# A change to a kernel

A Trainium2 kernel in raw Bass. Each change is traced through the code before it is run; then its result is given, and at the end why.

## The inputs

From the reference program:

~~~python
kernel_name = 'mk_macaron_d1_jaxref_r8_326379'
_drawn_inputs = setup_inputs
def setup_inputs(seed: int=0):
    np.random.seed(seed)
    _w = jnp.asarray
    def _L0_attn_setup():
        import jax, jax.numpy as jnp
        import numpy as np
        H = 16
        G = 4
        MAX_POS = 128
        key = jax.random.key(seed)
        ks = jax.random.split(key, 6)
        B, T, D = (8, 128, 128)
        hd = D // H
        s = 0.02
        return {'x': jax.random.normal(ks[0], (B, T, D), jnp.float32), 'Wq': jax.random.normal(ks[1], (D, D), jnp.float32) * s, 'Wk': jax.random.normal(ks[2], (hd * G, D), jnp.float32) * s, 'Wv': jax.random.normal(ks[3], (hd * G, D), jnp.float32) * s, 'Wo': jax.random.normal(ks[4], (D, D), jnp.float32) * s, 'E': jax.random.normal(ks[5], (2 * MAX_POS - 1, hd), jnp.float32) * s}
    _L0_attn_in = _L0_attn_setup()
    def _L0_ffn_setup():
        import jax, jax.numpy as jnp
        import numpy as np
        D_MODEL = 128
        M = 64
        INNER = 16
        key = jax.random.key(seed)
        ks = jax.random.split(key, 9)
        def init(k, shape, fan_in):
            bound = 1.0 / np.sqrt(fan_in)
            return jax.random.uniform(k, shape, jnp.float32, -bound, bound)
        x = jax.random.normal(ks[0], (16, 512, D_MODEL), dtype=jnp.float32)
        Win = init(ks[1], (D_MODEL, M), D_MODEL)
        bin_ = init(ks[2], (M,), D_MODEL)
        W1 = init(ks[3], (M, INNER), 1)
        b1 = init(ks[4], (M, INNER), 1)
        W2 = init(ks[5], (M, INNER), INNER)
        b2 = init(ks[6], (M,), INNER)
        Wout = init(ks[7], (M, D_MODEL), M)
        bout = init(ks[8], (D_MODEL,), M)
        return {'x': x, 'Win': Win, 'bin_': bin_, 'W1': W1, 'b1': b1, 'W2': W2, 'b2': b2, 'Wout': Wout, 'bout': bout}
    _L0_ffn_in = _L0_ffn_setup()
    _d = {'L0_attn_x': _L0_attn_in['x'], 'L0_attn_Wq': _L0_attn_in['Wq'], 'L0_attn_Wk': _L0_attn_in['Wk'], 'L0_attn_Wv': _L0_attn_in['Wv'], 'L0_attn_Wo': _L0_attn_in['Wo'], 'L0_attn_E': _L0_attn_in['E'], 'L0_ffn_Win': _L0_ffn_in['Win'], 'L0_ffn_bin_': _L0_ffn_in['bin_'], 'L0_ffn_W1': _L0_ffn_in['W1'], 'L0_ffn_b1': _L0_ffn_in['b1'], 'L0_ffn_W2': _L0_ffn_in['W2'], 'L0_ffn_b2': _L0_ffn_in['b2'], 'L0_ffn_Wout': _L0_ffn_in['Wout'], 'L0_ffn_bout': _L0_ffn_in['bout']}
    _x0 = _d['L0_attn_x']
    _d['L0_attn_x'] = jax.random.normal(jax.random.fold_in(jax.random.key(seed), 1), (2, 1024, 128), dtype=_x0.dtype)
    del _x0
    return _d
def setup_inputs(seed=0):
    import zlib
    import numpy as np
    out = dict(_drawn_inputs(seed))
    spreads = {}
    factors = {'L0_attn_Wq': 8.0,
     'L0_attn_Wk': 8.0,
     'L0_attn_Wv': 8.0,
     'L0_attn_Wo': 8.0,
     'L0_attn_E': 8.0,
     'L0_ffn_bin_': 8.0}
    for name, (base, spread) in spreads.items():
        noise = np.random.default_rng([zlib.crc32(name.encode()), seed]).standard_normal(out[name].shape)
        drawn = base * np.exp(spread * noise) if base else spread * noise
        out[name] = jnp.asarray(drawn.astype(out[name].dtype))
    for name, factor in factors.items():
        out[name] = (out[name] * factor).astype(out[name].dtype)
    return out
~~~

## The kernel

This version passes the check below. Parts that the changes do not touch are left out, as marked.

~~~python
from contextlib import ExitStack
import concourse.bass as bass
from concourse import mybir
F32 = mybir.dt.float32
BF16 = mybir.dt.bfloat16
ALU = mybir.AluOpType
ACT = mybir.ActivationFunctionType
AX_X = mybir.AxisListType.X
P = 128
B, T, D = 2, 1024, 128
H, G, HD = 16, 4, 8
REACH = 127
NE = 2 * REACH + 1
M, INNER = 64, 16
EPS = 1e-5
NT = B * T // P
QT = T // P
UNITS = B * H // 2
SETS = 4
BANK = 512
WIN = 3 * P
QEW = 256
SLOT = P + T * QEW + P
Q_PART = (0, 0, 0, 1, 1, 2)
K_PART = (0, 1, 2, 0, 1, 0)
KS = HD * len(Q_PART)
KM = KS + 3
QD = 3 * HD + 3
HB = 64
PE_UNITS, ACT_UNITS = 8, 4
OWN_UNITS = INNER - PE_UNITS - ACT_UNITS
ACT_ORDER = (0, 8, 1, 2, 9, 3, 4, 10, 5, 6, 11, 7)
assert sorted(ACT_ORDER) == list(range(PE_UNITS + ACT_UNITS)) and OWN_UNITS == ACT_UNITS
S_LEAD = 12
M_LEAD = S_LEAD - 8
Q_LEAD = 20
SLOTS = UNITS * QT
BODY = SETS * QT
LOOP_FROM = QT
LOOPS = (SLOTS - Q_LEAD - LOOP_FROM) // BODY
LOOP_TO = LOOP_FROM + LOOPS * BODY
def wait(eng, sem, value):
    if isinstance(value, int) and value <= 0:
        return
    eng.wait_ge(sem, value)
def hold(eng, passed):
    eng.sem_inc(passed, 1)
def over_slots(eng, slot):
    for n in range(-Q_LEAD, LOOP_FROM):
        slot((0, n), n)
    with eng.Fori(0, LOOPS) as turn:
        for j in range(LOOP_FROM, LOOP_FROM + BODY):
            slot((turn, j), None)
    for n in range(LOOP_TO, SLOTS + 2):
        slot((0, n), n)
def ahead(at, lead):
    return at[0], at[1] + lead
def slot_no(at, times=1, plus=0):
    return at[0] * (BODY * times) + (at[1] * times + plus)
def unit_no(at, times=1, plus=0):
    return at[0] * (SETS * times) + (at[1] // QT * times + plus)
def key_tile(at):
    return at[1] % QT
def set_of(at):
    return at[1] // QT % SETS
def loads_of(at, loads):
    return at[0] * (16 * loads) + 16 * loads * (at[1] // BODY + 1)
def within(static, lead, count=SLOTS):
    return static is None or 0 <= static + lead < count
def macaron_attention(nc, x, w_rows, w_channels, E_t, e_masks, k_shift, b_out, out):
    with ExitStack() as ctx:
        def sb(name, shape, dt):
            return ctx.enter_context(nc.sbuf_tensor(name, shape, dt))
        def sem(name):
            return ctx.enter_context(nc.semaphore(name))
        q_parts = nc.dram_tensor("q_parts", [2 * UNITS, QD, T], BF16, kind="Internal").ap()
        k_parts = nc.dram_tensor("k_parts", [B, 2 * G, 3 * HD, T], BF16, kind="Internal").ap()
        qe_dram = nc.dram_tensor("qe_dram", [SETS * 2, SLOT], F32, kind="Internal").ap()
        ps = ctx.enter_context(nc.psum_tensor("ps", [P, 8, BANK], F32))
        MISC, OUT_BANK, T_BANK, S_BANK = 0, 1, 2, 4
# ... lines 81 to 98 left out
        bias = sb("bias", [P, SETS, 2, QT, WIN], F32)
        q_set = sb("q_set", [P, SETS, 2, T], BF16)
# ... lines 101 to 114 left out
        used = [0]
        def part(cols, dt=F32):
            words = cols if dt == F32 else cols // 2
            v = room[:, used[0]:used[0] + words]
            used[0] += words
            return v if dt == F32 else v.bitcast(dt)
        w2_diag = part(PE_UNITS * P).rearrange("p (j n) -> p j n", j=PE_UNITS)
        x_in = part(NT * D).rearrange("p (t d) -> p t d", t=NT)
# ... lines 123 to 126 left out
        hidden = part(4 * T).rearrange("p (j t) -> p j t", j=4)
        stats = part(NT * 6).rearrange("p (t s) -> p t s", t=NT)
        mean_var = part(NT * 2).rearrange("p (t s) -> p t s", t=NT)
        var_eps = part(NT)
        rstd = part(NT)
        hidden_flat = hidden.rearrange("p j t -> p (j t)")
        q_rest = x_in.rearrange("p t d -> p (t d)")
        k_rest = hidden_flat[0:2 * G * HD, 0:NT * D]
        q32 = hidden_flat[:, NT * D:2 * NT * D]
        k32 = x_biased.rearrange("p t d -> p (t d)")[0:2 * G * HD, :]
        q_split = part(3 * NT * D, BF16).rearrange("p (s t) -> p s t", s=3)
        k_split_full = part(3 * NT * D, BF16)
        k_split = k_split_full[0:2 * G * HD, :].rearrange("p (s t) -> p s t", s=3)
# ... lines 140 to 154 left out
        consts_ready = sem("consts_ready")
# ... lines 156 to 182 left out
        q_in_psum = sem("q_in_psum")
        k_in_psum = sem("k_in_psum")
        v_in_psum = sem("v_in_psum")
        q_scaled = sem("q_scaled")
        k_shifted = sem("k_shifted")
        q_split_step = sem("q_split_step")
        k_split_by_act = sem("k_split_by_act")
        k_split_by_pool = sem("k_split_by_pool")
        v_cleared = sem("v_cleared")
        v_ready = sem("v_ready")
        q_stored = sem("q_stored")
        k_stored = sem("k_stored")
        q_loaded = [sem(f"q_loaded{s}") for s in range(SETS)]
        kv_loaded = [sem(f"kv_loaded{s}") for s in range(SETS)]
        qe_in_psum = sem("qe_in_psum")
        qe_staged = sem("qe_staged")
# ... lines 199 to 225 left out
        x_dram = x.rearrange("(t p) d -> p t d", p=P)
        out_dram = out.rearrange("(t p) d -> p t d", p=P)
        Q_LOADS, KV_LOADS = 6, 7
        block = ctx.enter_context(nc.Block())
        def near_tiles(qt):
            return [kt for kt in (qt - 1, qt, qt + 1) if 0 <= kt < QT]
        @block.sync
        def _(sp):
            for c in range(2):
                sp.dma_start(x_in[:, 8 * c:8 * c + 8, :], x_dram[:, 8 * c:8 * c + 8, :]).then_inc(x_loaded[c], 16)
            sp.wait_ge(consts_ready, 2)
            sp.dma_start(qe_dram[:, 0:P], zeros[:]).then_inc(pads_written, 16)
            sp.dma_start(qe_dram[:, SLOT - P:SLOT], zeros[:]).then_inc(pads_written, 16)
# ... lines 239 to 242 left out
            def store_q(b):
                sp.wait_ge(q_split_step, 5 * b + 5)
                for i in range(3):
                    dst = q_parts[b * H:(b + 1) * H, HD * i:HD * i + HD, :]
                    sp.dma_start(dst, q_split[:, i, b * T:(b + 1) * T]).then_inc(q_stored, 16)
            def store_k(b):
                sp.wait_ge(k_split_by_act, 3 * b + 3)
                for i in range(3):
                    dst = k_parts[b, :, HD * i:HD * i + HD, :]
                    sp.dma_start(dst, k_split[:, i, b * T:(b + 1) * T]).then_inc(k_stored, 16)
            def load_q(u, s):
                wait(sp, pv_done, QT * (u - SETS) + QT)
                hold(sp, sp_passed)
                for h in range(2):
                    for i, r in enumerate((0, 3, 5)):
                        times = Q_PART.count(i)
                        end = QD if i == 2 else HD * i + HD
                        src = one(q_parts.rearrange("(u h) r t -> u h r t", h=2)[:, h, HD * i:end, :], u)
                        rows = HB * h + HD * r
                        if times > 1:
                            src = src.rearrange("(o d) t -> o d t", o=1).broadcast_to([times, HD, T])
                        sp.dma_start(q_set[rows:rows + times * (end - HD * i), s, h, :], src).then_inc(q_loaded[s], 16)
            def load_kv(uk, s):
                for h in range(2):
                    for r, n in ((0, 3), (3, 2), (5, 1)):
                        b, g = (uk // G, uk % G)
                        if isinstance(uk, int):
                            src = k_parts[b].rearrange("(v g) r t -> g r v t", g=G)[g, 0:HD * n]
                        else:
                            src = k_parts[bass.ds(b, 1)].rearrange("o (v g) r t -> (o g) r v t", g=G)
                            src = src[bass.ds(g, 1), 0:HD * n].rearrange("o r v t -> (o r) v t")
                        rows = HB * h + HD * r
                        sp.dma_start(k_set[rows:rows + HD * n, s, :, :], src).then_inc(kv_loaded[s], 16)
                v_by_unit = v_all[:].rearrange("p b g k c -> p (b g) (k c)")
                src = v_by_unit[:, uk, :] if isinstance(uk, int) else v_by_unit[:, bass.ds(uk, 1), :]
                dst = v_set[:, s, :, :].rearrange("p k c -> p (k c)")
                if not isinstance(uk, int):
                    dst = v_set[:, s:s + 1, :, :].rearrange("p s k c -> p s (k c)")
                sp.dma_start(dst, src).then_inc(kv_loaded[s], 16)
            def one(ap, u):
                if isinstance(u, int):
                    return ap[u]
                v = ap[bass.ds(u, 1)]
                if len(v.shape) == 3:
                    return v.rearrange("o a b -> (o a) b")
                return v.rearrange("o a b c -> (o a) b c")
            def store_and_skew(u, s, h):
                sp.wait_ge(qe_staged, 8 * u + 4 * h + 4)
                hold(sp, sp_passed)
                wait(sp, bias_loaded[h], 16 * u)
                hold(sp, sp_passed)
                z = 2 * s + h
                dst = qe_dram[z, P:P + T * QEW].rearrange("(t p w) -> p t w", p=P, w=QEW)
                sp.dma_start(dst, qe_stage[:, h, :, :]).then_inc(qe_stored[h], 16)
                sp.wait_ge(qe_stored[h], 16 * u + 16)
                hold(sp, sp_passed)
                wait(sp, st_ready, 4 * QT * (u - SETS + 1))
                hold(sp, sp_passed)
                src = bass.AP(qe_dram.tensor, z * SLOT + P - 1, [[QEW - 1, P], [P * QEW, QT], [1, WIN]])
                sp.dma_start(bias[:, s, h, :, :], src).then_inc(bias_loaded[h], 16)
            def max_rows(u, s):
                sp.wait_ge(max_step, 5 * u + 5)
                hold(sp, sp_passed)
                for h in range(2):
                    for i in range(3):
                        row = HB * h + KS + i
                        sp.dma_start(q_set[row:row + 1, s, h, :],
                                     neg_part[QT * h:QT * h + QT, i, :]).then_inc(max_rows_placed, 16)
            def step(i, j, static, uk):
                if within(static, 3, UNITS) and static != -2:
                    load_q(i + 3, (j + 3) % SETS)
                    load_kv(uk, (j + 3) % SETS)
                if within(static, 2, UNITS):
                    store_and_skew(i + 2, (j + 2) % SETS, 1)
                if within(static, 1, UNITS):
                    max_rows(i + 1, (j + 1) % SETS)
                if within(static, 3, UNITS):
                    store_and_skew(i + 3, (j + 3) % SETS, 0)
            sp.wait_ge(k_ones, 1)
            store_q(0)
            sp.wait_ge(q_stored, 48)
            sp.wait_ge(pads_written, 48)
            load_q(0, 0)
            store_k(0)
            sp.wait_ge(k_stored, 48)
            sp.wait_ge(v_ready, NT)
            load_kv(0, 0)
            store_and_skew(0, 0, 0)
            load_q(1, 1)
            load_kv(0, 1)
            store_q(1)
            store_k(1)
            step(-2, -2 % SETS, -2, None)
            for i in range(-1, 1):
                step(i, i % SETS, i, (i + 3) // 2)
            sp.wait_ge(q_stored, 96)
            sp.wait_ge(k_stored, 96)
            with sp.Fori(0, LOOPS) as turn:
                for j in range(SETS):
                    step(turn * SETS + (1 + j), (1 + j) % SETS, None, turn * 2 + (2 + j // 2))
            for i in range(1 + LOOPS * SETS, UNITS):
                step(i, i % SETS, i, (i + 3) // 2)
            for c in range(4):
# ... lines 346 to 349 left out
        def _(pool):
            pool.memset(ident[:], 0.0).then_inc(ident_zero, 1)
            pool.wait_ge(ident_zero, 1)
            pool.affine_select(out=ident[:], in_=ident[:], compare_op=ALU.not_equal, fill=1.0, base=0,
                               pattern=[[-1, P]], channel_multiplier=1).then_inc(ident_ready, 1)
            pool.memset(minus_half[:], -0.5).then_inc(consts_ready, 1)
            pool.memset(zeros[:], 0.0).then_inc(consts_ready, 1)
            def rstd_of(f):
                pool.wait_ge(var_ready, f + 1)
                pool.tensor_tensor(rstd, var_eps, minus_half[:], ALU.pow).then_inc(rstd_ready, 1)
            def diagonals():
                for j in range(PE_UNITS):
                    pool.tensor_scalar(w2_diag[:, j, :], ident[:], w2_c[:, j:j + 1], None, ALU.mult).then_inc(diag_ready, 1)
            def x_biased_of(src):
                bout_all = bout[:].rearrange("p (o d) -> p o d", o=1).broadcast_to([P, NT, D])
                pool.tensor_tensor(x_biased, src, bout_all, ALU.add).then_inc(x_biased_ready, 1)
            pool.wait_ge(consts_ready, 2)
            rstd_of(0)
            pool.wait_ge(channels_loaded, 16)
            pool.wait_ge(ident_ready, 1)
            diagonals()
            pool.wait_ge(bout_loaded, 16)
            pool.tensor_scalar(bout[:], bout[:], 0.5, None, ALU.mult).then_inc(bout_halved, 1)
            pool.wait_ge(bout_halved, 1)
            x_biased_of(x_in)
            pool.memset(v_all[:], 0.0).then_inc(v_cleared, 1)
            pool.wait_ge(v_cleared, 1)
            pool.memset(v_all[:, :, :, :, HD:HD + 1], 1.0).then_inc(v_cleared, 1)
            pool.memset(k_set[:], 1.0).then_inc(k_ones, 1)
            rstd_of(1)
            for b in range(B):
                cols = slice(b * T, (b + 1) * T)
                for i, (dst, src) in enumerate(((k_rest, k32), (k32, k_rest))):
                    pool.wait_ge(k_split_by_act, 3 * b + i + 1)
                    pool.tensor_tensor(dst[:, cols], src[:, cols], k_split[:, i, cols],
                                       ALU.subtract).then_inc(k_split_by_pool, 1)
            def keep_last(u, h):
                pool.wait_ge(qe_staged, 8 * u + 4 * h + 4)
                wait(pool, bias_fixing, 2 * (2 * (u - 1) + h + 1))
                hold(pool, pool_passed)
                pool.tensor_copy(q_last[:, h, :], qe_stage[:, h, :, NE - 1:NE].rearrange("p t o -> p (t o)")
                                 ).then_inc(q_last_ready, 1)
            def fix(u, s, h):
# ... lines 393 to 400 left out
                last = q_last[:, h, :].rearrange("p (t o) -> p t o", o=1).broadcast_to([P, QT, P])
                pool.tensor_tensor(right, right, last, ALU.subtract).then_inc(bias_fixing, 1)
                pool.wait_ge(bias_fixing, 2 * head + 2)
                hold(pool, pool_passed)
                pool.affine_select(out=right, in_=right, compare_op=ALU.is_ge, fill=0.0, base=-1,
                                   pattern=[[0, QT], [-1, P]], channel_multiplier=1).then_inc(bias_ready, 1)
            def step(i, j, static):
                if within(static, 2, UNITS):
                    keep_last(i + 2, 1)
                    fix(i + 2, (j + 2) % SETS, 1)
                if within(static, 3, UNITS):
                    keep_last(i + 3, 0)
                    fix(i + 3, (j + 3) % SETS, 0)
# ... lines 414 to 425 left out
        def _(act):
            def xn_t_copy(f):
                for c in (0, 2):
                    act.wait_ge(xnt_in_psum, 4 * f + c + 1)
                    act.copy(xn_t[:, c * BANK:(c + 1) * BANK], ps[:, c, :]).then_inc(xnt_by_act, 1)
            def ffn(f):
# ... lines 432 to 435 left out
                for j in ACT_ORDER:
# ... lines 437 to 440 left out
                    else:
# ... lines 442 to 444 left out
                        dst, done = hidden_dve[:, j % 2, :], h_for_dve
                    act.activation(dst, s_t, ACT.Relu, bias=b1_c[:, j:j + 1], scale=w1_c[:, j:j + 1]).then_inc(done, 1)
            act.dma_start(w_row[:], w_rows).then_inc(rows_loaded, 16)
            act.dma_start(w_chan[:], w_channels).then_inc(channels_loaded, 16)
# ... lines 449 to 457 left out
            for b in range(B):
                for c in (2 * b, 2 * b + 1):
                    act.wait_ge(q_in_psum, c + 1)
                    act.mul(q32[:, c * BANK:(c + 1) * BANK], ps[:, c, :], (1.0 / HD) ** 0.5).then_inc(q_scaled, 1)
                for c in (2 * b, 2 * b + 1):
                    act.wait_ge(k_in_psum, c + 1)
                    act.activation(k32[:, c * BANK:(c + 1) * BANK], ps[0:2 * G * HD, 4 + c, :], ACT.Identity,
                                   bias=kshift[:, 0:1]).then_inc(k_shifted, 1)
            for b in range(B):
                cols = slice(b * T, (b + 1) * T)
                for i, src in enumerate((k32, k_rest, k32)):
                    if i == 0:
                        act.wait_ge(k_shifted, 2 * b + 2)
                    else:
                        act.wait_ge(k_split_by_pool, 2 * b + i)
                    act.copy(k_split[:, i, cols], src[:, cols]).then_inc(k_split_by_act, 1)
            def stage_qe(at):
                h, pair = key_tile(at) // 4, key_tile(at) % 4
                act.wait_ge(qe_in_psum, slot_no(at, 1, 1))
                wait(act, qe_stored[h], unit_no(at, 16))
                wait(act, q_last_ready, unit_no(at, 2, h - 1))
                act.copy(qe_stage[:, h, 2 * pair:2 * pair + 2, :].rearrange("p t w -> p (t w)"),
                         ps[:, MISC, :]).then_inc(qe_staged, 1)
            def slot(at, static):
                for t in range(4):
                    if within(static, 0):
                        act.wait_ge(st_ready, slot_no(at, 4, t + 1))
                        if t == 0:
                            wait(act, pv_done, slot_no(at, 1, -1))
                        act.activation(probs[:, 4 * (at[1] % 2) + t, :], ps[:, T_BANK + t % 2, :],
                                       ACT.Exp).then_inc(exp_done, 1)
                    if t == 0 and within(static, Q_LEAD - 1):
                        stage_qe(ahead(at, Q_LEAD - 1))
            over_slots(act, slot)
            for c in (0, 2):
                act.wait_ge(at_in_psum, c + 1)
                act.copy(xn_t[:, c * BANK:(c + 1) * BANK], ps[:, c, :]).then_inc(at_by_act, 1)
            xn_t_copy(2)
            ffn(1)
        @block.vector
        def _(dve):
            dve.memset(o_recip[:], 1.0).then_inc(attn_ready, 2)
            dve.memset(q_set[:], 0.0).then_inc(q_cleared, 1)
            def layer_norm(f, src):
                for t in range(NT):
                    if f == 0 and t % QT == 0:
# ... lines 504 to 506 left out
                    if f == 2 and t % 4 == 0:
                        dve.wait_ge(x2_ready, t // 4 + 1)
                    dve.bn_stats(stats[:, t, :], src[:, t, :]).then_inc(stats_ready, 1)
                for t in range(NT):
                    dve.wait_ge(stats_ready, NT * f + t + 1)
                    dve.bn_aggr(mean_var[:, t, :], stats[:, t, :]).then_inc(mean_ready, 1)
                dve.wait_ge(mean_ready, NT * (f + 1))
                dve.tensor_scalar(var_eps, mean_var[:, :, 1:2].rearrange("p t o -> p (t o)"), EPS, None,
                                  ALU.add).then_inc(var_ready, 1)
# ... lines 516 to 565 left out
            dve.wait_ge(e_loaded, 48)
            dve.tensor_copy(e_rev[:, NE:QEW], e_rev[:, NE - 1:NE]).then_inc(e_step, 1)
            dve.wait_ge(e_step, 1)
            dve.tensor_scalar(e_rel, e_rev, e_rev[:, 0:1], None, ALU.subtract).then_inc(e_step, 1)
            dve.wait_ge(e_step, 2)
            dve.tensor_copy(e_part[:, 0, :], e_rel).then_inc(e_step, 1)
            dve.wait_ge(e_step, 3)
            dve.tensor_tensor(e_rest, e_rel, e_part[:, 0, :], ALU.subtract).then_inc(e_step, 1)
            dve.wait_ge(e_step, 4)
            dve.tensor_copy(e_part[:, 1, :], e_rest).then_inc(e_step, 1)
            dve.wait_ge(e_step, 5)
            dve.tensor_tensor(e_part[:, 2, :], e_rest, e_part[:, 1, :], ALU.subtract).then_inc(e_step, 1)
            dve.wait_ge(e_step, 6)
            dve.tensor_scalar(e_rows[:], e_part[:, 0, :], e_mask[:, 0:1], None, ALU.mult).then_inc(e_ready, 1)
            for i in (1, 2):
                dve.wait_ge(e_ready, i)
                dve.scalar_tensor_tensor(out=e_rows[:], in0=e_part[:, i, :], scalar=e_mask[:, i:i + 1], in1=e_rows[:],
                                         op0=ALU.mult, op1=ALU.add).then_inc(e_ready, 1)
            for b in range(B):
                cols = slice(b * T, (b + 1) * T)
                dve.wait_ge(q_scaled, 2 * b + 2)
                dve.tensor_copy(q_split[:, 0, cols], q32[:, cols]).then_inc(q_split_step, 1)
                dve.wait_ge(q_split_step, 5 * b + 1)
                dve.tensor_tensor(q_rest[:, cols], q32[:, cols], q_split[:, 0, cols],
                                  ALU.subtract).then_inc(q_split_step, 1)
                dve.wait_ge(q_split_step, 5 * b + 2)
                dve.tensor_copy(q_split[:, 1, cols], q_rest[:, cols]).then_inc(q_split_step, 1)
                dve.wait_ge(q_split_step, 5 * b + 3)
                dve.tensor_tensor(q32[:, cols], q_rest[:, cols], q_split[:, 1, cols],
                                  ALU.subtract).then_inc(q_split_step, 1)
                dve.wait_ge(q_split_step, 5 * b + 4)
                dve.tensor_copy(q_split[:, 2, cols], q32[:, cols]).then_inc(q_split_step, 1)
            dve.wait_ge(v_in_psum, 1)
            dve.wait_ge(v_cleared, 2)
            for t in range(NT):
                dve.tensor_copy(v_all[:, t // QT, :, t % QT, 0:HD],
                                ps[:, MISC, 32 * t:32 * t + 32].rearrange("p (g d) -> p g d", g=G)
                                ).then_inc(v_ready, 1)
            def score_max(at, which):
                s, tile = set_of(at), 2 * key_tile(at) + which
                h, qt, par = tile // QT, tile % QT, s % 2
                near = len(near_tiles(qt)) * P
                first = (near_tiles(qt)[0] - qt + 1) * P
                base = S_BANK + 2 * which
                cols = ps[:, base:base + 2, :].rearrange("p b n -> p (b n)")
                if qt == 0:
                    dve.wait_ge(bias_ready, unit_no(at, 2, h + 1))
                dve.wait_ge(scores_ready, slot_no(at, 2, which + 1))
                wait(dve, near_done, slot_no(at, 2, which - 1))
                dve.tensor_reduce(far_max[:, par, tile:tile + 1], cols[:, near:2 * BANK], AX_X,
                                  ALU.max).then_inc(far_done, 1)
                dve.tensor_tensor_reduce(score_copy[:, tile % 2, 0:near],
                                         cols[:, 0:near],
                                         bias[:, s, h, qt, first:first + near], 1.0, -3.0e38, ALU.add, ALU.max,
                                         near_max[:, par, tile:tile + 1]).then_inc(near_done, 1)
            def unit_max(at):
                par = set_of(at) % 2
                dve.wait_ge(near_done, unit_no(at, 16, 16))
                dve.wait_ge(far_done, unit_no(at, 16, 16))
                dve.tensor_tensor(row_max[:], near_max[:, par, :], far_max[:, par, :], ALU.max).then_inc(row_max_ready, 1)
            def max_parts(at):
                dve.wait_ge(max_in_psum, unit_no(at, 1, 1))
                wait(dve, max_rows_placed, unit_no(at, 96))
                dve.tensor_scalar(neg_max[:, 0, :], ps[0:2 * QT, MISC, 0:P], -1.0, None, ALU.mult).then_inc(max_step, 1)
                dve.wait_ge(max_step, unit_no(at, 5, 1))
                dve.tensor_copy(neg_part[:, 0, :], neg_max[:, 0, :]).then_inc(max_step, 1)
                dve.wait_ge(max_step, unit_no(at, 5, 2))
                dve.tensor_tensor(neg_max[:, 1, :], neg_max[:, 0, :], neg_part[:, 0, :], ALU.subtract).then_inc(max_step, 1)
                dve.wait_ge(max_step, unit_no(at, 5, 3))
                dve.tensor_copy(neg_part[:, 1, :], neg_max[:, 1, :]).then_inc(max_step, 1)
                dve.wait_ge(max_step, unit_no(at, 5, 4))
                dve.tensor_tensor(neg_part[:, 2, :], neg_max[:, 1, :], neg_part[:, 1, :], ALU.subtract).then_inc(max_step, 1)
            def copy_out(at):
                dve.wait_ge(pv_done, unit_no(at, QT, QT))
                dve.wait_ge(attn_ready, unit_no(at, 2, 2))
                dve.tensor_copy(o_raw[:], ps[:, OUT_BANK, :]).then_inc(o_copied, 1)
            def normalise(at):
                dst = [attn[:, 4 * f:4 * f + 4, bass.ds(unit_no(at, 2 * HD), 2 * HD)]
                       .rearrange("p c (h d) -> p c h d", h=2) for f in range(2)]
                dve.wait_ge(o_in_psum, unit_no(at, 1, 1))
                o = ps[:, MISC, :].rearrange("p (c h f j) -> p c h f j", c=4, h=2, f=2)
                dve.reciprocal(o_recip[:].rearrange("p c (a o) -> p c a o", o=1),
                               ps[:, MISC, :].rearrange("p (c a j) -> p c a j", c=4, a=4)[:, :, :, HD:HD + 1]
                               ).then_inc(recip_ready, 1)
                r = o_recip[:].rearrange("p c (h f o) -> p c h f o", h=2, f=2)
                dve.wait_ge(recip_ready, unit_no(at, 1, 1))
                for f in range(2):
                    dve.tensor_tensor(dst[f], o[:, :, :, f, 0:HD], r[:, :, :, f, :].broadcast_to([P, 4, 2, HD]),
                                      ALU.mult).then_inc(attn_ready, 1)
            def slot(at, static):
                if key_tile(at) == QT - M_LEAD and within(static, M_LEAD):
                    max_parts(ahead(at, M_LEAD))
                if key_tile(at) == 1 and within(static, -QT):
                    normalise(ahead(at, -QT))
                s_at = ahead(at, S_LEAD)
                if within(static, S_LEAD):
                    score_max(s_at, 0)
                if key_tile(at) == 0 and within(static, -QT):
                    copy_out(ahead(at, -QT))
                if within(static, S_LEAD):
                    score_max(s_at, 1)
                    if key_tile(s_at) == QT - 1:
                        unit_max(s_at)
            over_slots(dve, slot)
            for c in (1, 3):
                dve.wait_ge(at_in_psum, c + 1)
                dve.tensor_copy(xn_t[:, c * BANK:(c + 1) * BANK], ps[:, c, :]).then_inc(at_by_dve, 1)
            for c in range(4):
                dve.wait_ge(proj_in_psum, c + 1)
                cols = x1[:, 4 * c:4 * c + 4, :].rearrange("p t d -> p (t d)")
                dve.tensor_tensor(cols, ps[:, 4 + c, :], cols, ALU.add).then_inc(x2_ready, 1)
            layer_norm(2, x1[:])
            ffn(1, xn)
        @block.tensor
        def _(pe):
            def transposes(f):
                for c in range(4):
                    for t in range(4 * c, 4 * c + 4):
                        pe.wait_ge(xn_ready, NT * f + t + 1)
                        last = pe.transpose(ps[:, c, P * (t % 4):P * (t % 4) + P], xn[:, t, :], ident[:])
                    last.then_inc(xnt_in_psum, 1)
                pe.wait_ge(xnt_by_act, 2 * f + 2)
                pe.wait_ge(xnt_by_dve, 2 * f + 2)
            def ffn(f):
# ... lines 690 to 702 left out
                for t in range(NT):
# ... lines 704 to 706 left out
                    if t % 4 == 3:
                        last.then_inc(y_in_psum, 1)
            pe.wait_ge(ident_ready, 1)
            transposes(0)
# ... lines 711 to 715 left out
            for c in range(4):
                cols = slice(c * BANK, (c + 1) * BANK)
                pe.matmul(ps[:, c, :], wq, xn_t[:, cols], start=True, stop=True).then_inc(q_in_psum, 1)
                pe.matmul(ps[0:2 * G * HD, 4 + c, :], wk, xn_t[:, cols],
                          start=True, stop=True).then_inc(k_in_psum, 1)
            pe.wait_ge(q_scaled, 1)
            for t in range(NT):
                last = pe.matmul(ps[:, MISC, 32 * t:32 * t + 32], xn_t[:, P * t:P * t + P], wv, start=True, stop=True)
            last.then_inc(v_in_psum, 1)
            pe.wait_ge(q_scaled, 4)
            pe.wait_ge(k_shifted, 4)
            pe.wait_ge(v_ready, NT)
            pe.wait_ge(e_ready, 3)
            def qe(at):
                s, h, pair = set_of(at), key_tile(at) // 4, key_tile(at) % 4
                if key_tile(at) == 0:
                    pe.wait_ge(q_loaded[s], loads_of(at, Q_LOADS))
                wait(pe, qe_staged, slot_no(at))
                for i in range(2):
                    qt = 2 * pair + i
                    last = pe.matmul(ps[:, MISC, QEW * i:QEW * i + QEW], q_set[:, s, h, P * qt:P * qt + P],
                                     e_rows[:], start=True, stop=True)
                last.then_inc(qe_in_psum, 1)
            def scores(at, which):
                s, tile = set_of(at), 2 * key_tile(at) + which
                h, qt = tile // QT, tile % QT
                near = near_tiles(qt)
                order = near + [kt for kt in range(QT) if kt not in near]
                wait(pe, near_done, slot_no(at, 2, which - 1))
                wait(pe, far_done, slot_no(at, 2, which - 1))
                i = 0
                while i < QT:
                    n = 1
                    while (i + n < QT and order[i + n] == order[i] + n and (i + n) % 4
                           and (order[i + n] > qt) == (order[i] > qt)):
                        n += 1
                    kt = order[i]
                    last = pe.matmul(ps[:, S_BANK + 2 * which + i // 4, P * (i % 4):P * (i % 4 + n)],
                                     q_set[:, s, h, P * qt:P * qt + P],
                                     k_set[:, s, int(kt > qt), P * kt:P * (kt + n)], start=True, stop=True)
                    i += n
                last.then_inc(scores_ready, 1)
            def exponents(at, t):
                s, kt = set_of(at), key_tile(at)
# ... lines 760 to 778 left out
            def weigh(at):
                s, kt = set_of(at), key_tile(at)
                if kt == 0:
                    wait(pe, o_copied, unit_no(at))
                pe.wait_ge(exp_done, slot_no(at, 4, 4))
                for t in range(4):
                    last = pe.matmul(ps[32 * t:32 * t + 32, OUT_BANK, :], v_set[:, s, kt, :],
                                     probs[:, 4 * (at[1] % 2) + t, :], start=(kt == 0), stop=(kt == QT - 1))
                last.then_inc(pv_done, 1)
            def max_to_rows(at):
                pe.wait_ge(row_max_ready, unit_no(at, 1, 1))
                pe.transpose(ps[0:2 * QT, MISC, 0:P], row_max[:], ident[:]).then_inc(max_in_psum, 1)
            def outputs_to_rows(at):
                pe.wait_ge(o_copied, unit_no(at, 1, 1))
                for c in range(4):
                    last = pe.transpose(ps[:, MISC, P * c:P * c + P], o_raw[:, P * c:P * c + P], ident[:])
                last.then_inc(o_in_psum, 1)
            def misc_free(at, static):
                if within(static, Q_LEAD - 1):
                    pe.wait_ge(qe_staged, slot_no(at, 1, Q_LEAD))
            def slot(at, static):
                kt = key_tile(at)
                s_at = ahead(at, S_LEAD)
                if within(static, 0):
                    if kt == 0:
                        pe.wait_ge(max_rows_placed, unit_no(at, 96, 96))
                        pe.wait_ge(bias_ready, unit_no(at, 2, 2))
                    exponents(at, 0)
                    exponents(at, 1)
                if within(static, S_LEAD):
                    if key_tile(s_at) == 0:
                        pe.wait_ge(kv_loaded[set_of(s_at)], loads_of(s_at, KV_LOADS))
                    scores(s_at, 0)
                if within(static, 0):
                    exponents(at, 2)
                if kt == QT - M_LEAD and within(static, M_LEAD):
                    misc_free(at, static)
                    max_to_rows(ahead(at, M_LEAD))
                if kt == 1 and within(static, -QT):
                    misc_free(at, static)
                    outputs_to_rows(ahead(at, -QT))
                if within(static, -1):
                    weigh(ahead(at, -1))
                if within(static, 0):
                    exponents(at, 3)
                if within(static, S_LEAD):
                    scores(s_at, 1)
                if within(static, Q_LEAD):
                    if kt == QT - M_LEAD and within(static, M_LEAD):
                        pe.wait_ge(max_step, unit_no(ahead(at, M_LEAD), 5, 1))
                    if kt == 1 and within(static, -QT):
                        pe.wait_ge(attn_ready, unit_no(ahead(at, -QT), 2, 4))
                    qe(ahead(at, Q_LEAD))
            over_slots(pe, slot)
            pe.wait_ge(attn_ready, 2 * UNITS + 2)
            for c in range(4):
                for t in range(4 * c, 4 * c + 4):
                    b, qt = t // QT, t % QT
                    last = pe.transpose(ps[:, c, P * (t % 4):P * (t % 4) + P],
                                        attn[:, qt, b * D:b * D + D], ident[:])
                last.then_inc(at_in_psum, 1)
            pe.wait_ge(at_by_act, 2)
            pe.wait_ge(at_by_dve, 2)
            for t in range(NT):
                last = pe.matmul(ps[:, 4 + t // 4, P * (t % 4):P * (t % 4) + P], xn_t[:, P * t:P * t + P], wo,
                                 start=True, stop=True)
                if t % 4 == 3:
                    last.then_inc(proj_in_psum, 1)
            transposes(2)
            ffn(1)
def kernel(L0_attn_x, L0_attn_Wq, L0_attn_Wk, L0_attn_Wv, L0_attn_Wo, L0_attn_E, L0_ffn_Win, L0_ffn_bin_,
# ... lines 850 to 854 left out
    E = np.asarray(L0_attn_E)
# ... lines 856 to 863 left out
    arrays = {
# ... lines 865 to 867 left out
        "E_t": np.tile(E[::-1].T, (P // HD, 1)),
        "e_masks": masks,
        "k_shift": np.concatenate([np.tile(E[NE - 1], G), np.tile(E[0], G)])[:, None],
# ... lines 871 to 874 left out
    for name, a in arrays.items():
        a = np.ascontiguousarray(a)
        feeds[f"in_{name}"] = a
        args.append(nc.dram_tensor(f"in_{name}", a.shape, my.dt.from_np(a.dtype), kind="ExternalInput").ap())
    args.append(nc.dram_tensor("out", [B * T, D], F32, kind="ExternalOutput").ap())
# ... lines 880 to 883 left out
~~~

## The check

Each version is built for the chip and then run in the instruction-level simulator with its race detector on. The run must end, and the outputs must be finite and agree with the reference within bounds. A version can fail by a data race, a semaphore race, a deadlock, NaN or inf, wrong values, a read of memory that it has not written, or a refusal by the build. The simulator fills memory that was never written with NaN and refuses most reads of bytes that still belong to an earlier tile. The race detector takes semaphore waits and drains, with what follows from them, as order. Queue order serves between TensorE's matmuls and transposes, except in the row-tile case below; on another engine it does not order a compute instruction's write after an earlier compute instruction's read, whatever the distance. It also counts as data races, when nothing orders them, two engines on one PSUM bank and 32-partition quadrant, reads included; two matmuls from different row tiles of one tiling mode into one bank and quadrant; and two Pool instructions in which different Q7 cores both read or both write the same 16 partitions, the cores being counted from each operand's start partition. A wait on an engine's compute instruction covers its earlier compute instructions. Most reads of SBUF or PSUM bytes last written under another tensor's name are refused, padding included.

## Change 1, to the kernel above

~~~diff
--- before.py
+++ after.py
@@ -186,8 +186,7 @@
         q_scaled = sem("q_scaled")
         k_shifted = sem("k_shifted")
         q_split_step = sem("q_split_step")
-        k_split_by_act = sem("k_split_by_act")
-        k_split_by_pool = sem("k_split_by_pool")
+        k_split_step = sem("k_split_step")
         v_cleared = sem("v_cleared")
         v_ready = sem("v_ready")
         q_stored = sem("q_stored")
@@ -229,6 +228,8 @@
         block = ctx.enter_context(nc.Block())
         def near_tiles(qt):
             return [kt for kt in (qt - 1, qt, qt + 1) if 0 <= kt < QT]
+        def qe_bank(static):
+            return OUT_BANK if static is not None and static < -2 and static % 2 else MISC
         @block.sync
         def _(sp):
             for c in range(2):
@@ -246,7 +247,7 @@
                     dst = q_parts[b * H:(b + 1) * H, HD * i:HD * i + HD, :]
                     sp.dma_start(dst, q_split[:, i, b * T:(b + 1) * T]).then_inc(q_stored, 16)
             def store_k(b):
-                sp.wait_ge(k_split_by_act, 3 * b + 3)
+                sp.wait_ge(k_split_step, 5 * b + 5)
                 for i in range(3):
                     dst = k_parts[b, :, HD * i:HD * i + HD, :]
                     sp.dma_start(dst, k_split[:, i, b * T:(b + 1) * T]).then_inc(k_stored, 16)
@@ -286,7 +287,7 @@
                 if len(v.shape) == 3:
                     return v.rearrange("o a b -> (o a) b")
                 return v.rearrange("o a b c -> (o a) b c")
-            def store_and_skew(u, s, h):
+            def store_qe(u, s, h):
                 sp.wait_ge(qe_staged, 8 * u + 4 * h + 4)
                 hold(sp, sp_passed)
                 wait(sp, bias_loaded[h], 16 * u)
@@ -294,10 +295,12 @@
                 z = 2 * s + h
                 dst = qe_dram[z, P:P + T * QEW].rearrange("(t p w) -> p t w", p=P, w=QEW)
                 sp.dma_start(dst, qe_stage[:, h, :, :]).then_inc(qe_stored[h], 16)
+            def load_skewed(u, s, h):
                 sp.wait_ge(qe_stored[h], 16 * u + 16)
                 hold(sp, sp_passed)
                 wait(sp, st_ready, 4 * QT * (u - SETS + 1))
                 hold(sp, sp_passed)
+                z = 2 * s + h
                 src = bass.AP(qe_dram.tensor, z * SLOT + P - 1, [[QEW - 1, P], [P * QEW, QT], [1, WIN]])
                 sp.dma_start(bias[:, s, h, :, :], src).then_inc(bias_loaded[h], 16)
             def max_rows(u, s):
@@ -309,30 +312,36 @@
                         sp.dma_start(q_set[row:row + 1, s, h, :],
                                      neg_part[QT * h:QT * h + QT, i, :]).then_inc(max_rows_placed, 16)
             def step(i, j, static, uk):
-                if within(static, 3, UNITS) and static != -2:
+                if within(static, 3, UNITS):
                     load_q(i + 3, (j + 3) % SETS)
                     load_kv(uk, (j + 3) % SETS)
                 if within(static, 2, UNITS):
-                    store_and_skew(i + 2, (j + 2) % SETS, 1)
+                    store_qe(i + 2, (j + 2) % SETS, 1)
+                    load_skewed(i + 2, (j + 2) % SETS, 1)
                 if within(static, 1, UNITS):
                     max_rows(i + 1, (j + 1) % SETS)
                 if within(static, 3, UNITS):
-                    store_and_skew(i + 3, (j + 3) % SETS, 0)
+                    store_qe(i + 3, (j + 3) % SETS, 0)
+                    load_skewed(i + 3, (j + 3) % SETS, 0)
             sp.wait_ge(k_ones, 1)
             store_q(0)
             sp.wait_ge(q_stored, 48)
             sp.wait_ge(pads_written, 48)
             load_q(0, 0)
             store_k(0)
+            load_q(1, 1)
             sp.wait_ge(k_stored, 48)
             sp.wait_ge(v_ready, NT)
             load_kv(0, 0)
-            store_and_skew(0, 0, 0)
-            load_q(1, 1)
+            for h in range(2):
+                store_qe(0, 0, h)
+            for h in range(2):
+                load_skewed(0, 0, h)
             load_kv(0, 1)
+            store_qe(1, 1, 0)
+            load_skewed(1, 1, 0)
             store_q(1)
             store_k(1)
-            step(-2, -2 % SETS, -2, None)
             for i in range(-1, 1):
                 step(i, i % SETS, i, (i + 3) // 2)
             sp.wait_ge(q_stored, 96)
@@ -354,6 +363,7 @@
                                pattern=[[-1, P]], channel_multiplier=1).then_inc(ident_ready, 1)
             pool.memset(minus_half[:], -0.5).then_inc(consts_ready, 1)
             pool.memset(zeros[:], 0.0).then_inc(consts_ready, 1)
+            pool.wait_ge(consts_ready, 2)
             def rstd_of(f):
                 pool.wait_ge(var_ready, f + 1)
                 pool.tensor_tensor(rstd, var_eps, minus_half[:], ALU.pow).then_inc(rstd_ready, 1)
@@ -363,7 +373,6 @@
             def x_biased_of(src):
                 bout_all = bout[:].rearrange("p (o d) -> p o d", o=1).broadcast_to([P, NT, D])
                 pool.tensor_tensor(x_biased, src, bout_all, ALU.add).then_inc(x_biased_ready, 1)
-            pool.wait_ge(consts_ready, 2)
             rstd_of(0)
             pool.wait_ge(channels_loaded, 16)
             pool.wait_ge(ident_ready, 1)
@@ -377,12 +386,6 @@
             pool.memset(v_all[:, :, :, :, HD:HD + 1], 1.0).then_inc(v_cleared, 1)
             pool.memset(k_set[:], 1.0).then_inc(k_ones, 1)
             rstd_of(1)
-            for b in range(B):
-                cols = slice(b * T, (b + 1) * T)
-                for i, (dst, src) in enumerate(((k_rest, k32), (k32, k_rest))):
-                    pool.wait_ge(k_split_by_act, 3 * b + i + 1)
-                    pool.tensor_tensor(dst[:, cols], src[:, cols], k_split[:, i, cols],
-                                       ALU.subtract).then_inc(k_split_by_pool, 1)
             def keep_last(u, h):
                 pool.wait_ge(qe_staged, 8 * u + 4 * h + 4)
                 wait(pool, bias_fixing, 2 * (2 * (u - 1) + h + 1))
@@ -463,21 +466,13 @@
                     act.wait_ge(k_in_psum, c + 1)
                     act.activation(k32[:, c * BANK:(c + 1) * BANK], ps[0:2 * G * HD, 4 + c, :], ACT.Identity,
                                    bias=kshift[:, 0:1]).then_inc(k_shifted, 1)
-            for b in range(B):
-                cols = slice(b * T, (b + 1) * T)
-                for i, src in enumerate((k32, k_rest, k32)):
-                    if i == 0:
-                        act.wait_ge(k_shifted, 2 * b + 2)
-                    else:
-                        act.wait_ge(k_split_by_pool, 2 * b + i)
-                    act.copy(k_split[:, i, cols], src[:, cols]).then_inc(k_split_by_act, 1)
-            def stage_qe(at):
+            def stage_qe(at, bank):
                 h, pair = key_tile(at) // 4, key_tile(at) % 4
                 act.wait_ge(qe_in_psum, slot_no(at, 1, 1))
                 wait(act, qe_stored[h], unit_no(at, 16))
                 wait(act, q_last_ready, unit_no(at, 2, h - 1))
                 act.copy(qe_stage[:, h, 2 * pair:2 * pair + 2, :].rearrange("p t w -> p (t w)"),
-                         ps[:, MISC, :]).then_inc(qe_staged, 1)
+                         ps[:, bank, :]).then_inc(qe_staged, 1)
             def slot(at, static):
                 for t in range(4):
                     if within(static, 0):
@@ -487,7 +482,7 @@
                         act.activation(probs[:, 4 * (at[1] % 2) + t, :], ps[:, T_BANK + t % 2, :],
                                        ACT.Exp).then_inc(exp_done, 1)
                     if t == 0 and within(static, Q_LEAD - 1):
-                        stage_qe(ahead(at, Q_LEAD - 1))
+                        stage_qe(ahead(at, Q_LEAD - 1), qe_bank(static and static - 1))
             over_slots(act, slot)
             for c in (0, 2):
                 act.wait_ge(at_in_psum, c + 1)
@@ -581,26 +576,31 @@
                 dve.wait_ge(e_ready, i)
                 dve.scalar_tensor_tensor(out=e_rows[:], in0=e_part[:, i, :], scalar=e_mask[:, i:i + 1], in1=e_rows[:],
                                          op0=ALU.mult, op1=ALU.add).then_inc(e_ready, 1)
-            for b in range(B):
+            def split(parts, value, rest, b, step):
                 cols = slice(b * T, (b + 1) * T)
-                dve.wait_ge(q_scaled, 2 * b + 2)
-                dve.tensor_copy(q_split[:, 0, cols], q32[:, cols]).then_inc(q_split_step, 1)
-                dve.wait_ge(q_split_step, 5 * b + 1)
-                dve.tensor_tensor(q_rest[:, cols], q32[:, cols], q_split[:, 0, cols],
-                                  ALU.subtract).then_inc(q_split_step, 1)
-                dve.wait_ge(q_split_step, 5 * b + 2)
-                dve.tensor_copy(q_split[:, 1, cols], q_rest[:, cols]).then_inc(q_split_step, 1)
-                dve.wait_ge(q_split_step, 5 * b + 3)
-                dve.tensor_tensor(q32[:, cols], q_rest[:, cols], q_split[:, 1, cols],
-                                  ALU.subtract).then_inc(q_split_step, 1)
-                dve.wait_ge(q_split_step, 5 * b + 4)
-                dve.tensor_copy(q_split[:, 2, cols], q32[:, cols]).then_inc(q_split_step, 1)
+                dve.tensor_copy(parts[:, 0, cols], value[:, cols]).then_inc(step, 1)
+                dve.wait_ge(step, 5 * b + 1)
+                dve.tensor_tensor(rest[:, cols], value[:, cols], parts[:, 0, cols], ALU.subtract).then_inc(step, 1)
+                dve.wait_ge(step, 5 * b + 2)
+                dve.tensor_copy(parts[:, 1, cols], rest[:, cols]).then_inc(step, 1)
+                dve.wait_ge(step, 5 * b + 3)
+                dve.tensor_tensor(value[:, cols], rest[:, cols], parts[:, 1, cols], ALU.subtract).then_inc(step, 1)
+                dve.wait_ge(step, 5 * b + 4)
+                dve.tensor_copy(parts[:, 2, cols], value[:, cols]).then_inc(step, 1)
+            dve.wait_ge(q_scaled, 2)
+            split(q_split, q32, q_rest, 0, q_split_step)
+            dve.wait_ge(k_shifted, 2)
+            split(k_split, k32, k_rest, 0, k_split_step)
             dve.wait_ge(v_in_psum, 1)
             dve.wait_ge(v_cleared, 2)
             for t in range(NT):
                 dve.tensor_copy(v_all[:, t // QT, :, t % QT, 0:HD],
                                 ps[:, MISC, 32 * t:32 * t + 32].rearrange("p (g d) -> p g d", g=G)
                                 ).then_inc(v_ready, 1)
+            dve.wait_ge(q_scaled, 4)
+            split(q_split, q32, q_rest, 1, q_split_step)
+            dve.wait_ge(k_shifted, 4)
+            split(k_split, k32, k_rest, 1, k_split_step)
             def score_max(at, which):
                 s, tile = set_of(at), 2 * key_tile(at) + which
                 h, qt, par = tile // QT, tile % QT, s % 2
@@ -653,8 +653,6 @@
                     dve.tensor_tensor(dst[f], o[:, :, :, f, 0:HD], r[:, :, :, f, :].broadcast_to([P, 4, 2, HD]),
                                       ALU.mult).then_inc(attn_ready, 1)
             def slot(at, static):
-                if key_tile(at) == QT - M_LEAD and within(static, M_LEAD):
-                    max_parts(ahead(at, M_LEAD))
                 if key_tile(at) == 1 and within(static, -QT):
                     normalise(ahead(at, -QT))
                 s_at = ahead(at, S_LEAD)
@@ -662,6 +660,8 @@
                     score_max(s_at, 0)
                 if key_tile(at) == 0 and within(static, -QT):
                     copy_out(ahead(at, -QT))
+                if key_tile(at) == QT - M_LEAD and within(static, M_LEAD):
+                    max_parts(ahead(at, M_LEAD))
                 if within(static, S_LEAD):
                     score_max(s_at, 1)
                     if key_tile(s_at) == QT - 1:
@@ -726,14 +726,14 @@
             pe.wait_ge(k_shifted, 4)
             pe.wait_ge(v_ready, NT)
             pe.wait_ge(e_ready, 3)
-            def qe(at):
+            def qe(at, bank):
                 s, h, pair = set_of(at), key_tile(at) // 4, key_tile(at) % 4
                 if key_tile(at) == 0:
                     pe.wait_ge(q_loaded[s], loads_of(at, Q_LOADS))
-                wait(pe, qe_staged, slot_no(at))
+                wait(pe, qe_staged, slot_no(at) if bank == MISC else slot_no(at, 1, -1))
                 for i in range(2):
                     qt = 2 * pair + i
-                    last = pe.matmul(ps[:, MISC, QEW * i:QEW * i + QEW], q_set[:, s, h, P * qt:P * qt + P],
+                    last = pe.matmul(ps[:, bank, QEW * i:QEW * i + QEW], q_set[:, s, h, P * qt:P * qt + P],
                                      e_rows[:], start=True, stop=True)
                 last.then_inc(qe_in_psum, 1)
             def scores(at, which):
@@ -828,7 +828,7 @@
                         pe.wait_ge(max_step, unit_no(ahead(at, M_LEAD), 5, 1))
                     if kt == 1 and within(static, -QT):
                         pe.wait_ge(attn_ready, unit_no(ahead(at, -QT), 2, 4))
-                    qe(ahead(at, Q_LEAD))
+                    qe(ahead(at, Q_LEAD), qe_bank(static))
             over_slots(pe, slot)
             pe.wait_ge(attn_ready, 2 * UNITS + 2)
             for c in range(4):
~~~

### Trace

1. The diff in order:
   - `k_split_by_act` and `k_split_by_pool` become `k_split_step`.
   - `qe_bank` is new; early odd slots use OUT_BANK (1), all others MISC (0).
   - `store_k` waits `5 * b + 5`.
   - `store_and_skew` becomes `store_qe` plus `load_skewed`.
   - The SP prologue is reordered, and `step(-2, ...)` goes.
   - Pool's `consts_ready` wait moves up; Pool's K subtractions go.
   - ACT's K copies go; `stage_qe` takes a bank.
   - DVE gets `split`; batch 1 of Q and K now comes after the v copies.
   - `max_parts` moves behind `score_max(s_at, 0)`.
   - PE's `qe` takes a bank, with a looser wait on it.

2. Do PE and ACT agree on the bank? PE slot n makes index n+20 in `qe_bank(n)`. ACT slot m reads index m+19 in `qe_bank(static and static - 1)`, which is PE's slot m-1. m=-19 gives -20, MISC; m=-2 gives -3, OUT; m=-1 gives -2, MISC; m=0 gives `qe_bank(0)`, MISC; None gives MISC. They agree everywhere.

3. Is a bank rewritten before it has been staged? Index 1 (OUT) waits for 0 and index 2 (MISC) for `qe_staged` 2. Index 3 (OUT) waits for 2, so index 1 has been read. The last OUT index is 17, at n=-3; index 18 waits for 18. `weigh` first writes bank 1 at n=1, later in the PE queue, so `wait(pe, qe_staged, slot_no(at) if bank == MISC else ...)` closes it. The Q projection's bank 1 was released by `pe.wait_ge(q_scaled, 4)`.

4. Does the max transpose in MISC still have its bank? At n=-4 `misc_free` waits for `qe_staged` 16, which covers indices 0 to 15. `qe` index 16 (MISC) then waits for `max_step` 1, after DVE's only PSUM read. Index 17 goes to OUT. Closed.

5. Can the moved `max_parts` deadlock? At n=-4 DVE first runs `score_max` of slot 8, which needs `scores_ready` 17 and `bias_ready` 3. PE issues `scores(s_at, 0)` ahead of `max_to_rows`, and bias 3 needs only indices 8 to 11, staged long before. `near_max` for unit 1 has the other parity from unit 0. At the tail, n=116, there is no score slot 128 and `max_parts` runs alone. No cycle; `fix` is partly left out.

6. SP prologue, counts. `load_q(1, 1)` follows `q_stored` 48, which is all three batch-0 stores. `store_qe(0, 0, 1)` needs `qe_staged` 8: indices 4 to 7 need no `q_last_ready`. Index 8 needs `q_loaded[1]` at 96, already issued. The removed step(-2) stored heads (0,1) and (1,0), and both are now explicit. Step -1 gives `uk` = 1 for unit 2. The counts hold.

7. `split` itself: five increments per batch, with waits at 5b+1 to 5b+4 between dependent operations. The rewrite of `value` waits for step 3, past both earlier reads. The K operands are 64 partitions from partition 0, in SBUF and legal on VectorE. Arithmetic and order within a batch are sound.

8. Where do the split's scratch bytes live? `q_rest` is `x_in`, `k_rest` and `q32` are `hidden`, and `k32` is `x_biased`; x_in and hidden are printed as `part(...)` slices of `room`. The line defining `room` is left out, so sizes have to decide whether it is separate.
   - bias: 4·2·8·384·4 = 98304 bytes per partition.
   - q_set 4·2·1024·2 = 16384; k_set the same, by its indices and the bf16 `k_parts`; qe_stage 2·8·256·4 = 16384. Subtotal 147456.
   - Printed parts in words: w2_diag 1024, x_in 2048, hidden 4096, stats 96, mean_var 32, var_eps and rstd 32, q_split 3072, k_split 3072: 13472 words, 53888 bytes. x_biased and xn add 8192 each: 70272.
   - Together 217728, before x1, xn_t, attn, probs, v_all and score_copy.

   The Trainium skill's SBUF page gives 224 KiB per partition, about 208 KiB (212992) usable. x1, xn_t and attn at 8192 each alone bring it to 242304, beyond even 224 KiB.

9. So `room` must lie over an attention buffer. Of those printed, only `bias` (24576 words) can hold at least 13472 words in one run. `diagonals` and `x_biased_of` being written as reusable functions fits scratch that attention overwrites. With `used = [0]` at bias word 0, w2_diag is words 0 to 1023 and x_in 1024 to 3071. That is exactly `bias[:, 0, 0]` (3072 words), and batch 1 of `q_rest` is words 2048 to 3071.

10. Does anything order DVE's batch-1 split against `load_skewed(0, 0, 0)`? Before the change, both Q batches were split ahead of the v copies, so SP's `sp.wait_ge(v_ready, NT)` covered them. ACT's K copies came ahead of `stage_qe` in its queue and waited for Pool's subtractions, so `qe_staged` covered K. Both covers are gone.

11. Now the path by hand. DVE finishes v copy 16, then waits `q_scaled` 4 and runs `split(q_split, q32, q_rest, 1, ...)`. PE beside `v_ready` 16 waits only `q_scaled` 4, `k_shifted` 4, `e_ready` 3, `q_loaded[0]` 96 and, for its banks, `qe_staged`. ACT stages indices 0 to 7 on `qe_in_psum` alone. SP passes `qe_staged` 8 and `qe_stored[0]` 16; `wait(sp, st_ready, ...)` has value 32·(0-4+1), which is negative and skipped. Then `sp.dma_start(bias[:, s, h, :, :], src)` writes words 0 to 3071. Nothing on this path waits for `q_split_step` above 5 or `k_split_step` above 5. SP's first such wait is in `store_q(1)`, issued after the loads of (0,0), (0,1) and (1,0).

12. Would another starting word rescue it? The three loads before `store_q(1)` cover words 0 to 9215. With x_biased and xn among the parts, as their use suggests, room is at least 17568 words long and cannot start past word 7008. Batch-1 `q_rest` then starts by word 9056, inside that range.

13. Pool's moved wait passes only function definitions and keeps its place in Pool's queue, and every increment it needs precedes it. Harmless.

14. Weighing: bank alternation, counts and queue cycles close. The unordered pair is DVE's batch-1 accesses to `q_rest` (and the K scratch) against the first bias DMA writes. It depends on the overlay, which the byte sum forces. Damaged K or Q parts could also give wrong values, but the race exists on every schedule and is met first. The forecast is a data race.

Verdict before the run: it fails with a data race (chance of passing: 12 in 100).

### Result

The version failed with a data race.

~~~text
RaceCondition: Single-core race (core 0)
WRITE(bias) without proper synchronization with prior op READ(bias) which is DVE instruction #166, but this WRITE is only synchronized with DVE instructions through #162. The current op is SDMA packets on HWDGE queue of SP (qSPDynamicHW) engines 0,1,2,3,4,5,6,7,8,9,10,11,12,13,14,15 (#32 on engine 0).
Prior Instruction I-2622 : DVE TensorTensor wait:S[q_split_step]>=8 out=[dt.float32@bias_set+13312:[[24576, 128], [1, 1024]]] in=[dt.float32@bias_set+2048:[[24576, 128], [1, 1024]], dt.bfloat16@bias_set+32064:[[49152, 128], [1, 1024]]] op=AluOpType.subtract  update:S[q_split_step]++1
Current Instruction I-104 :  SP DMACopy out=[dt.float32@bias_set:[[24576, 128], [384, 8], [1, 384]]] in=[dt.float32@qe_dram_set+127:[[255, 128], [32768, 8], [1, 384]]] queue=qSPDynamicHW mode=Copy oob_is_err=True cce_op=AluOpType.bypass single_packet=False ant_dge_precooked=True  update:S[bias_loaded0]+=16
~~~

## Trying a fix

Steps 10 and 11 found it. Prior I-2622, waiting `q_split_step` 8, is batch 1's second subtraction, reading `q_rest` at word 2048; current I-104 is `load_skewed(0, 0, 0)`, ordered only through DVE #162. SP must wait for the last K split; DVE order covers Q.

~~~diff
--- before.py
+++ after.py
@@ -336,4 +336,5 @@
             for h in range(2):
                 store_qe(0, 0, h)
+            sp.wait_ge(k_split_step, 5 * B)
             for h in range(2):
                 load_skewed(0, 0, h)
~~~

`k_split_step` ends at 10, and its last increment follows every split of both batches on DVE, so all scratch reads and writes precede the first bias load. Those splits need `q_scaled` 4 and `k_shifted` 4, produced by PE and ACT without these SP loads, so no cycle arises. The stores still read `q_split` and `k_split`, but each later load waits for a store issued behind them. Left-out Pool and DVE lines remain the risk. Chance of passing: 88 in 100.

The patched version passed the check.

The pass confirms that the wait closes the reported race and brings no deadlock; the patched version was not run on a chip. It cures the fault with more order than needed: `load_skewed(0, 0, 0)` overlays the scratch `q_rest`, whose last batch-1 read is `q_split_step` 9. That load gives up its overlap with batch 1's K split. Whether `k32` lies under the next load, that of (0, 1), rests on left-out lines; the same wait covers it there.

## Why change 1 failed

By the check's rule only semaphore waits and drains, with what follows from them, order a DMA write after an engine's read. Before the change SP's `sp.wait_ge(v_ready, NT)` did that for Q, since both batches' splits preceded the v copies.

On a chip the DMA could overwrite Q remainders still being read (not run); the Trainium skill's architecture page calls unsynced access to the same memory a real hazard.

The trace in hindsight. The forecast was right, and by the real cause. Step 11 decided it. Step 9's placement rested on the left-out `room` line; the message confirms it, since the read starts at word 2048 and the write covers 3072 words from 0. Step 8 took the sizes of `k_set`, `x_biased` and `xn` from their use, and the overlay they led to is real.

Step 12 does not hold as an answer to its question. It counts the load of (1, 0), words 6144 to 9215, as unordered. That load follows a wait for `qe_staged` 12, and PE makes index 11 only after `scores` has waited for `near_done` 5, which DVE raises after all its splits. A room that began at word 4096 or later would have put batch 1 of `q_rest` beyond the unordered loads; the message shows that it begins at word 0.

The K scratch of steps 10 and 14 is not named by the message. The message's output at word 13312 is batch 1 of `q32`, so `hidden` starts at word 10240 and `k_rest` holds words 10240 to 12287. They lie under the load of (1, 1), which SP issues after `store_k(1)` has waited for `k_split_step` 10, so step 14's unordered K scratch is false of `k_rest`. For `k32` it rests on the left-out line of `x_biased`. The patched version orders every bias load after the last K split.

To carry over. When work moves behind the instruction whose semaphore a DMA issuer waits on, list every scratch buffer that work touches, work out which words of the later tensor it overlays, and look for a remaining wait that covers it, directly or through waits on other engines.
